# A change to a kernel

A Trainium2 kernel in raw Bass. Each change is traced through the code before it is run; then its result is given, and at the end why.

## The inputs

The reference program's inputs, by name, type and shape:

~~~text
L0_attn_x: float32 [8, 256, 128]
L0_attn_Wq: float32 [128, 128]
L0_attn_bq: float32 [128]
L0_attn_Wk: float32 [128, 128]
L0_attn_bk: float32 [128]
L0_attn_Wv: float32 [128, 128]
L0_attn_bv: float32 [128]
L0_attn_Wo: float32 [128, 128]
L0_attn_bo: float32 [128]
L0_ffn_router_w: float32 [8, 128]
L0_ffn_router_bias: float32 [8]
L0_ffn_sw1: float32 [128, 256]
L0_ffn_sw3: float32 [128, 256]
L0_ffn_sw2: float32 [256, 128]
L0_ffn_ew1: float32 [8, 128, 128]
L0_ffn_ew2: float32 [8, 128, 128]
~~~

## The kernel

This version passes the check below. Parts that the changes do not touch are left out, as marked.

~~~python
from contextlib import ExitStack
import numpy as np
import concourse.bass as bass
from concourse import mybir
F32 = mybir.dt.float32
F32R = mybir.dt.float32r
ALU = mybir.AluOpType
ACT = mybir.ActivationFunctionType
AX = mybir.AxisListType
P = 128
NB, S = 8, 256
H, HD = 16, 8
TOK = NB * S
NTILE = TOK // P
GT = 512
NG = TOK // GT
TPG = GT // P
QT = S // P
NAB, NPAIR = 2, 8
HPS = 4
SPB = H // HPS
NSTEP = NB * SPB
NRING = 2
NMAX = 3
LEAD = 6
NSLOT = 4
NE = 8
PIECES = 16
NSH = 2
NHB = 3
VW = HD + 1
ROW0 = HD * NAB
ZERO_ROW = 96
SCALE = float(np.float32(1.0) / np.sqrt(np.float32(HD)))
EPS = 1e-5
SPLIT = 512 + NE * P + 256
W1, W3, E1, W2, E2, RW = 0, 256, 512, 512 + NE * P, 512 + NE * P + 256, 512 + 2 * NE * P + 256
WCOLS = RW + NE
def build_layer(nc, x, w_attn, b_rows, w_ffn, out):
    ctx = ExitStack()
    with ctx:
        def sb(name, shape, dt=F32):
            return ctx.enter_context(nc.sbuf_tensor(name, shape, dt))
        def sem(name):
            return ctx.enter_context(nc.semaphore(name))
        gate_dram = nc.dram_tensor("gate_scratch", (NE, TOK), F32, kind="Internal").ap()
        wa_all = sb("wa", [P, 4 * P + 3])
        wa = wa_all[:, 0:4 * P].rearrange("p (w d) -> p w d", w=4)
        bqkv = wa_all[:, 4 * P:]
        brow = sb("brow", [P, P + NE])
        bo_all = sb("bo_all", [P, P])
        wf = sb("wf", [P, RW])
        rw = sb("rw", [P, NE])
        wf_hi = sb("wf_hi", [P, RW], F32R)
        rw_parts = sb("rw_parts", [P, 2, NE], F32R)
        ident = sb("ident", [P, P])
        earlier = sb("earlier", [P, NE, NE])
        minus_half = sb("minus_half", [P, TPG])
        zero_col = sb("zero_col", [P, 1])
        one_rows = sb("one_rows", [2, 1, S], F32R)
        xs = sb("xs", [P, NTILE, P])
# ... lines 62 to 67 left out
        qstack = sb("qstack", [P, NSLOT, NPAIR, S], F32R)
        kstack = sb("kstack", [P, NSLOT, NAB, NPAIR, S], F32R)
# ... lines 70 to 93 left out
        picked = sb("picked", [P, TPG, NE])
        den = sb("den", [P, TPG])
        den_ok = sb("den_ok", [P, TPG])
        den_inv = sb("den_inv", [P, TPG])
        equal_share = sb("equal_share", [P, TPG])
        comb = sb("comb", [P, TPG, NE])
        comb_t = sb("comb_t", [NE, 2, S])
        sh_hi = kstack[:, 0, :, :, :].rearrange("p a r q -> p (a r q)").rearrange("p (j t) -> p j t", j=NSH)
        sh_lo = kstack[:, 1, :, :, :].rearrange("p a r q -> p (a r q)").rearrange("p (j t) -> p j t", j=NSH)
        gates = [kstack[:, 2 + i, :, :, :].rearrange("p a r q -> p (a r q)").rearrange("p (e t) -> p e t", e=NE).bitcast(F32)
                 for i in range(2)]
        ffn = probs_mem[:, :].rearrange("p (n t) -> p n t", n=8)
        act_out, hid, acc_t = ffn[:, 0:2, :], ffn[:, 2:2 + NHB, :], ffn[:, 5, :]
        res2 = ffn[:, 6, :].rearrange("p (t d) -> p t d", t=TPG)
        stats2 = ffn[:, 7, 0:6 * TPG].rearrange("p (t n) -> p t n", t=TPG)
        mv2 = ffn[:, 7, 64:64 + 2 * TPG].rearrange("p (t n) -> p t n", t=TPG)
        rstd2 = ffn[:, 7, 128:128 + TPG]
        ring = [ctx.enter_context(nc.psum_tensor(f"ring{i}", [P, 512], F32)) for i in range(NRING)]
        max_bank = [ctx.enter_context(nc.psum_tensor(f"max_bank{i}", [P, 512], F32)) for i in range(NMAX)]
        pv_bank = ctx.enter_context(nc.psum_tensor("pv_bank", [P, 512], F32))
        misc_bank = [ctx.enter_context(nc.psum_tensor(f"misc_bank{i}", [P, 512], F32)) for i in range(2)]
        pro_bank = ring + misc_bank
        shared_bank = [max_bank[0:2], ring[0:2]]
# ... lines 117 to 120 left out
        ident_set, rows_set, zero_set, earlier_set = sem("ident_set"), sem("rows_set"), sem("zero_set"), sem("earlier_set")
# ... lines 122 to 126 left out
        first_q_loaded = sem("first_q_loaded")
        ones_loaded = [sem(f"ones_loaded{i}") for i in range(NSLOT)]
        stack_loaded = [sem(f"stack_loaded{i}") for i in range(NSLOT)]
        shift_loaded = [sem(f"shift_loaded{i}") for i in range(2)]
        max_scores, max_taken, top_split = sem("max_scores"), sem("max_taken"), sem("top_split")
        scores_made, probs_made, pv_made, pv_taken = sem("scores_made"), sem("probs_made"), sem("pv_made"), sem("pv_taken")
        misc_made, misc_act, misc_dve = sem("misc_made"), sem("misc_act"), sem("misc_dve")
        dve_chain, pool_chain = sem("dve_chain"), sem("pool_chain")
        xb_made, stats_made, rstd_made, y_made, yt_hi_made = (
            sem("xb_made"), sem("stats_made"), sem("rstd_made"), sem("y_made"), sem("yt_hi_made"))
        route_dve, route_pool = sem("route_dve"), sem("route_pool")
        gate_stored, gates_loaded = (
            [sem(f"{n}{i}") for i in range(2)] for n in ("gate_stored", "gates_loaded"))
        rw_split, w_hi_made, w_split = sem("rw_split"), sem("w_hi_made"), sem("w_split")
        up_made, act_made, hid_made, hi_made, down_made = (
            sem("up_made"), sem("act_made"), sem("hid_made"), sem("hi_made"), sem("down_made"))
        lo_made = [sem("lo_made_even"), sem("lo_made_odd")]
        acc_taken, fin_made, fin_stats, fin_rstd, fin_out = (
            sem("acc_taken"), sem("fin_made"), sem("fin_stats"), sem("fin_rstd"), sem("fin_out"))
        out_stored = sem("out_stored")
        UP0 = NSTEP
        EX0 = UP0 + NG * NSH
        NEX = NG * NE
        NHID = NG * NSH + NEX
        LAG = 2
        LAST = EX0 + NEX + LAG + 9
        HALVES = [(t, half) for t in range(-LEAD, LAST) for half in range(2)]
        jobs = {h: [] for h in HALVES}
        PRO = [(k, g) for g in range(NG) for k in ("xT", "k", "q", "v")] + [("bo", 0)]
# ... lines 156 to 158 left out
        PRE = 10
        for n in range(PRE, len(PRO)):
            jobs[(n - PRE + 1) // 2 - LEAD, (n - PRE + 1) % 2].append(("project", n))
        for b in range(NB):
            jobs[SPB * b - 2, 0].append(("shift", b))
            first = SPB * (b + 1)
            when = {"norm": 2, "attT": 3, "wo": 4, "y": 5, "yT": 7}
            if b == NB - 1:
                when = {"norm": 1, "attT": 3, "wo": 5, "y": 9, "yT": 11}
            for kind, half_tick in when.items():
                jobs[first + half_tick // 2, half_tick % 2].append((kind, b))
            late = b // 2 == NG - 1
            router = 2 * EX0 if late else 2 * first + (9 if b < 2 else 8)
            jobs[router // 2, router % 2].append(("router", b))
            if b % 2:
                for kind, n in (("route0", 1), ("sig", 2), ("route1", 3), ("route2", 4), ("route3", 6),
                                ("rank", 8), ("route4", 9), ("den", 10), ("route5", 11)):
                    n = router + n * (2 if late else 1)
                    jobs[n // 2, n % 2].append((kind, b // 2))
                comb_tick = {NG - 1: EX0 + 16, NG - 2: EX0 + 1}.get(b // 2, router // 2 + 7)
                for i in range(2):
                    jobs[comb_tick, i].append(("combT", b - 1 + i))
        for g in range(NG):
            jobs[max(UP0 + 1, EX0 + NE * (g - 1)), 1].append(("load gates", g))
        for n in range(NG * NSH):
            jobs[UP0 + n, 1].append(("hidden", n))
        for m in range(NEX):
            jobs[EX0 + m, 0].append(("hidden", NG * NSH + m))
            jobs[EX0 + m + LAG, 1].append(("down", m))
            if m % NE == NE - 1:
                g = m // NE
                for kind, i in (("accT", 0), ("finT", 1), ("rstd2", 2), ("norm2", 7)):
                    jobs[EX0 + m + LAG + 1 + i, 0].append((kind, g))
        def step(t):
            return 0 <= t < NSTEP
        PRO_TAKER = {(k, g): "dve" if k == "bo" or k in ("q", "k") and g < 2 else "act" for k, g in PRO}
        PRO_READ = {"act": pro_act, "dve": pro_dve}
        pro_taken = {u: sum(PRO_TAKER[w] == PRO_TAKER[u] for w in PRO[:n + 1]) for n, u in enumerate(PRO)}
        hi_order = [u for u in PRO if u[0] in ("q", "k")]
        def wait_pro(eng, u):
            eng.wait_ge(PRO_READ[PRO_TAKER[u]], pro_taken[u])
        def wait_hi(eng, u):
            eng.wait_ge(qk_hi_made, hi_order.index(u) + 1)
        TAKER = {"shift": "act", "norm": "dve",
                 "attT": "act", "wo": "dve", "yT": "dve", "router": "act", "combT": "act"}
        MISC_READ = {"act": misc_act, "dve": misc_dve}
# ... lines 205 to 207 left out
        def heads_of(i):
            n, k = divmod(i % SPB, 2)
            return [(n, 2 * j + k) for j in range(HPS)]
        def misc_of(u):
            return misc_bank[made[u] % 2]
        def wait_taken(eng, u):
            eng.wait_ge(MISC_READ[TAKER[u[0]]], taken[u])
        def wait_parts(eng, i, g, lo):
            u = ("qk"[i], g)
            if not lo:
                wait_hi(eng, u)
            elif g < 2:
                wait_pro(eng, u)
            else:
                eng.wait_ge(qk_lo_made, hi_order.index(u) - 3)
        def wait_stack(eng, b):
            s = b % NSLOT
            eng.wait_ge(stack_loaded[s], 16 * (9 * (b // NSLOT + 1) + 2 * (b // NSLOT) - (3 if s == 0 else 0)))
            if b == 0:
                eng.wait_ge(first_q_loaded, 16 * 3)
        def link(eng, chain, count, ins):
            count[0] += 1
            ins.then_inc(chain, 1)
            eng.wait_ge(chain, count[0])
        def hidden_parts(n):
            g, j = divmod(n, NSH)
            return sh_hi[:, j, tokens(g)], sh_lo[:, j, tokens(g)]
        def lo_by_dve(n):
            return n % 2 == 0 or n == NG * NSH - 1
        def tokens(g):
            return slice(g * GT, (g + 1) * GT)
        def tiles(g):
            return slice(g * TPG, (g + 1) * TPG)
        def stack_q(eng, b):
            g, t0 = b // 2, b % 2 * S
            eng.wait_ge(q_cleared[b % NSLOT], 1)
            for i, part in enumerate((0, 0, 1)):
                wait_parts(eng, 0, g, part)
                r = 32 * i + ROW0
                eng.dma_start(qstack[r:r + NAB * HD, b % NSLOT, :, :].bitcast(F32),
                              parts[g][:, 0, part, t0:t0 + S].bitcast(F32)).then_inc(
                                  stack_loaded[b % NSLOT] if b else first_q_loaded, 16)
        block = ctx.enter_context(nc.Block())
        @block.sync
        def _(sp):
            xg = x.rearrange("b (t p) d -> p (b t) d", p=P)
            outg = out.rearrange("b (t p) d -> p (b t) d", p=P)
            sp.dma_start(xs[:, tiles(0), :], xg[:, tiles(0), :]).then_inc(x_loaded[0], 16)
            for g in range(1, NG):
                sp.dma_start(xs[:, tiles(g), :], xg[:, tiles(g), :]).then_inc(x_loaded[g], 16)
            sp.dma_start(brow[:, :], b_rows.to_broadcast([P, P + NE])).then_inc(brow_loaded, 16)
            def move(dst, src):
                return sp.dma_start(dst.bitcast(F32), src.bitcast(F32))
            def ones(b):
                sp.wait_ge(rows_set, 1)
                sp.wait_ge(k_cleared[b], 1)
                for ab in range(NAB):
                    move(kstack[32 * ab:32 * ab + 2, b, ab, :, :],
                         one_rows[:, :, :].to_broadcast([2, NPAIR, S])).then_inc(ones_loaded[b], 16)
            def stack(b):
                s, g, t0 = b % NSLOT, b // 2, (b % 2) * S
                if b < NSLOT:
                    ones(b)
                else:
                    sp.wait_ge(scores_made, 4 * SPB * (b - NSLOT + 1))
                    for r in (0, 32):
                        move(qstack[r:r + 2, s, :, :], kstack[ZERO_ROW:ZERO_ROW + 2, s, 0, :, :]).then_inc(stack_loaded[s], 16)
                for i, part in ((0, 0), (2, 0), (1, 1)):
                    wait_parts(sp, 1, g, part)
                    for ab in range(NAB):
                        r = 32 * i + ROW0 + HD * ab
                        move(kstack[r:r + HD, s, ab, :, :],
                             parts[g][64 * ab:64 * ab + 64, 1, part, t0:t0 + S]).then_inc(stack_loaded[s], 16)
                if b:
                    stack_q(sp, b)
            def load_gates(g):
                if g < 2:
                    sp.wait_ge(scores_made, 4 * NSTEP)
                else:
                    sp.wait_ge(hid_made, NG * NSH + NE * (g - 1))
                for i in range(2):
                    sp.wait_ge(gate_stored[i], 16 * (g + 1))
                src = gate_dram.rearrange("(o e) t -> o e t", o=1)[:, :, tokens(g)]
                sp.dma_start(gates[g % 2], src.to_broadcast([P, NE, GT])).then_inc(gates_loaded[g % 2], 16)
            for b in range(3):
                stack(b)
            for tick, half in HALVES:
                for kind, b in jobs[tick, half]:
                    if kind == "shift":
                        wait_taken(sp, (kind, b))
                        for ab in range(NAB):
                            move(qstack[32 * ab:32 * ab + 2, b % NSLOT, :, :],
                                 top_rows[16 * ab:16 * ab + 16, b % 2, :]).then_inc(shift_loaded[b % 2], 16)
                        if b == 0:
                            stack(3)
                    if kind == "combT":
                        wait_taken(sp, (kind, b))
                        sp.dma_start(gate_dram[:, b * S:(b + 1) * S], comb_t[:, b % 2, :]).then_inc(gate_stored[b % 2], 16)
                    if kind == "norm2":
                        sp.wait_ge(fin_out, b + 1)
                        sp.dma_start(outg[:, tiles(b), :], xs[:, tiles(b), :]).then_inc(out_stored, 16)
                    if kind == "load gates":
                        load_gates(b)
                if half and step(tick) and tick % SPB == 3 and tick // SPB + NSLOT < NB:
                    stack(tick // SPB + NSLOT)
                    if tick // SPB + NSLOT == NB - 1:
                        for b in (NB - 2, NB - 1):
                            wait_stack(sp, b)
                        sp.dma_start(wf[:, :], w_ffn[:, 0:RW]).then_inc(wf_loaded, 16)
            sp.wait_ge(out_stored, 16 * NG)
        @block.gpsimd
        def _(pool):
            cnt = [0]
            def chain(ins):
                link(pool, pool_chain, cnt, ins)
            chain(pool.memset(ident[:, :], 0.0))
            pool.affine_select(out=ident[:, :], in_=ident[:, :], compare_op=ALU.not_equal, fill=1.0, base=0,
                               pattern=[[-1, P]], channel_multiplier=1).then_inc(ident_set, 1)
            pool.memset(one_rows[:, :, :].bitcast(F32), 1.0).then_inc(rows_set, 1)
            def clear(s):
                pool.memset(kstack[:, s, :, :, :].bitcast(F32), 0.0).then_inc(k_cleared[s], 1)
                pool.memset(qstack[:, s, :, :].bitcast(F32), 0.0).then_inc(q_cleared[s], 1)
            clear(2)
            stack_q(pool, 0)
# ... lines 332 to 348 left out
            for g in range(NG):
                pool.tensor_tensor(xs[:, tiles(g), :], xs[:, tiles(g), :],
                                   bo_all[:, None, :].to_broadcast([P, TPG, P]), ALU.add).then_inc(xb_made, 1)
            cuts = [slice(c, c + SPLIT // PIECES) for c in range(0, SPLIT, SPLIT // PIECES)]
            assert cuts[-1].stop == SPLIT
            for tick, half in HALVES:
                piece = 2 * (tick - SPB * (NSLOT + 1)) + half
                if 0 <= piece < PIECES:
# ... lines 357 to 360 left out
                    c = cuts[piece]
                    pool.tensor_scalar(wf_hi[:, c], wf[:, c], 1.0, None, ALU.mult).then_inc(w_hi_made, 1)
                    pool.wait_ge(w_hi_made, piece + 1)
                    pool.tensor_tensor(wf_lo[:, c], wf[:, c], wf_hi[:, c].bitcast(F32), ALU.subtract).then_inc(w_split, 1)
                for kind, n in jobs[tick, half]:
                    if kind == "wo":
                        pool.wait_ge(stats_made, n + 1)
                        chain(pool.tensor_scalar(rstd1[:, :], mv1[:, :, 1], EPS, None, ALU.add))
                        pool.tensor_tensor(rstd1[:, :], rstd1[:, :], minus_half[:, 0:QT], ALU.pow).then_inc(rstd_made, 1)
                    if kind == "rstd2":
                        pool.wait_ge(fin_stats, n + 1)
                        chain(pool.tensor_scalar(rstd2, mv2[:, :, 1], EPS, None, ALU.add))
                        pool.tensor_tensor(rstd2, rstd2, minus_half[:, :], ALU.pow).then_inc(fin_rstd, 1)
                    if kind == "route0":
                        wait_taken(pool, ("router", 2 * n + 1))
                        pool.tensor_scalar(expl[:, :, :], expl[:, :, :], 1.0, None, ALU.add).then_inc(route_pool, 1)
                    if kind == "route1":
                        pool.wait_ge(route_dve, 3 * n + 1)
                        chain(pool.tensor_tensor(sel[:, :, :], sig[:, :, :],
                                                 brow[:, None, P:].to_broadcast([P, TPG, NE]), ALU.add))
                        for t in range(TPG):
                            ins = pool.tensor_tensor(diff[:, t, :, :], sel[:, t, None, :].to_broadcast([P, NE, NE]),
                                                     sel[:, t, :, None].to_broadcast([P, NE, NE]), ALU.subtract)
                        chain(ins)
                    if kind == "route2":
# ... lines 386 to 389 left out
                    if kind == "route3":
# ... lines 391 to 393 left out
                        pool.tensor_tensor(diff[:, :, :, :], diff[:, :, :, :], tie[:, :, :, :],
                                           ALU.add).then_inc(route_pool, 1)
                    if kind == "route4":
                        pool.wait_ge(route_dve, 3 * n + 2)
                        chain(pool.tensor_scalar(mask[:, :, :], rank[:, :, :], 1.5, None, ALU.is_lt))
                        pool.tensor_tensor(picked[:, :, :], mask[:, :, :], sig[:, :, :], ALU.mult).then_inc(route_pool, 1)
                    if kind == "route5":
# ... lines 401 to 408 left out
                        if n:
                            pool.wait_ge(misc_made, made["combT", 2 * n - 1])
                        pool.tensor_tensor(comb[:, :, :], picked[:, :, :], mask[:, :, :], ALU.add).then_inc(route_pool, 1)
                    if kind == "hidden" and n < NG * NSH and not lo_by_dve(n):
                        pool.wait_ge(hi_made, n + 1)
# ... lines 414 to 416 left out
        def _(act):
            act.dma_start(wa_all[:, :], w_attn).then_inc(wa_loaded, 16)
            act.dma_start(rw[:, :], w_ffn[:, RW:]).then_inc(rw_loaded, 16)
            def take_projection(n):
                kind, g = PRO[n]
                bank = pro_bank[n % len(pro_bank)]
                if kind == "bo":
                    return
                act.wait_ge(pro_made, n + 1)
                if kind == "xT":
                    nc.scalar.copy(xt[:, g, :], bank[:, :]).then_inc(pro_act, 1)
                elif kind == "v":
                    nc.scalar.copy(v_parts[:, g * TPG * H // 2:(g + 1) * TPG * H // 2, 0:3:2, 0:HD],
                                   bank[:, :].rearrange("p (n k d) -> p n k d", k=2, d=HD)).then_inc(pro_act, 1)
                else:
                    i = "qk".index(kind)
                    if n == 1:
                        act.wait_ge(wa_loaded, 16)
                    nc.scalar.activation(parts[g][:, i, 0, :], bank[:, :], ACT.Identity,
                                         bias=bqkv[:, i:i + 1]).then_inc(qk_hi_made, 1)
# ... lines 437 to 439 left out
            def hi_part(n):
                act.wait_ge(hid_made, n + 1)
                nc.scalar.copy(hidden_parts(n)[0], hid[:, n % NHB, :]).then_inc(hi_made, 1)
            for n in range(PRE):
                take_projection(n)
            for tick, half in HALVES:
                for c in (2 * half, 2 * half + 1):
                    if step(tick):
                        k = 4 * tick + c
                        act.wait_ge(scores_made, k + 1)
                        if tick >= 2:
                            act.wait_ge(pv_made, tick - 1)
                        if k == 4:
                            act.wait_ge(qk_lo_made, 4)
                        nc.scalar.activation(probs[:, k // 2 % 4, c % 2 * 512:(c % 2 + 1) * 512], ring[k % NRING][:, :],
                                             ACT.Exp, scale=SCALE).then_inc(probs_made, 1)
                    if c == 2 and step(tick - 1) and tick % 2 == 0:
                        i = tick - 1
                        act.wait_ge(pv_made, i + 1)
                        nc.scalar.copy(att_raw[:, i // SPB % 2, i % SPB // 2, :], pv_bank[:, 0:S]).then_inc(pv_taken, 1)
                for kind, b in jobs[tick, half]:
                    if TAKER.get(kind) == "act" or kind == "yT":
                        act.wait_ge(misc_made, made[kind, b])
                    if kind == "project":
                        take_projection(b)
                    if kind in TAKER:
                        misc = misc_of((kind, b))
                    if kind == "shift":
                        if b >= 2:
                            act.wait_ge(shift_loaded[b % 2], 32 * (b // 2))
                        nc.scalar.copy(top_rows[:, b % 2, :], misc[0:NAB * 2 * NPAIR, 0:S]).then_inc(misc_act, 1)
                    if kind == "attT":
                        nc.scalar.copy(att_t[:, :], misc[:, 0:S]).then_inc(misc_act, 1)
                    if kind == "yT":
                        nc.scalar.copy(yt_hi[:, b * S:(b + 1) * S], misc[:, 0:S]).then_inc(yt_hi_made, 1)
                    if kind == "router":
                        if b % 2 == 0 and b:
                            act.wait_ge(route_dve, 3 * (b // 2) - 2)
                        nc.scalar.activation(expl[:, QT * (b % 2):QT * (b % 2) + QT, :],
                                             misc[:, 0:QT * NE].rearrange("p (t e) -> p t e", e=NE), ACT.Exp,
                                             scale=-1.0).then_inc(misc_act, 1)
                    if kind == "combT":
                        if b >= 2:
                            act.wait_ge(gate_stored[b % 2], 16 * (b // 2))
                        nc.scalar.copy(comb_t[:, b % 2, :], misc[0:NE, 0:S]).then_inc(misc_act, 1)
                    if kind == "hidden":
                        act.wait_ge(up_made, b + 1)
                        if b >= 2:
                            act.wait_ge(hid_made, b - 1)
                        if b < NG * NSH:
                            nc.scalar.activation(act_out[:, b % 2, :], shared_bank[b % 2][0][:, :], ACT.Silu).then_inc(act_made, 1)
                        else:
                            nc.scalar.activation(act_out[:, b % 2, :], expert_bank[(b - NG * NSH) % 3][:, :], ACT.Gelu).then_inc(act_made, 1)
                        if 0 < b <= NG * NSH:
                            hi_part(b - 1)
                    if kind == "accT":
                        act.wait_ge(down_made, NE * (b + 1))
                        if b:
                            act.wait_ge(fin_made, b)
                        nc.scalar.copy(acc_t, max_bank[b % 2][:, :]).then_inc(acc_taken, 1)
        @block.vector
        def _(dve):
            cnt = [0]
            def chain(ins):
                link(dve, dve_chain, cnt, ins)
            dve.memset(zero_col[:, :], 0.0).then_inc(zero_set, 1)
            dve.wait_ge(zero_set, 1)
            def clear(tile, n, cleared):
                dve.tensor_copy(tile, zero_col[:, :].to_broadcast([P, n])).then_inc(cleared, 1)
            def take_projection(n):
                kind, g = PRO[n]
# ... lines 511 to 517 left out
                if kind == "bo":
                    dve.wait_ge(brow_loaded, 16)
                    dve.wait_ge(pro_made, n + 1)
                    dve.tensor_tensor(bo_all[:, :], bank[:, 0:P], brow[:, 0:P], ALU.add).then_inc(pro_dve, 1)
            for s in range(2):
                clear(kstack[:, s, :, :, :].rearrange("p a r q -> p (a r q)"), NAB * NPAIR * S, k_cleared[s])
                clear(qstack[:, s, :, :].rearrange("p r q -> p (r q)"), NPAIR * S, q_cleared[s])
            dve.memset(pv_bank[:, :], 0.0).then_inc(pv_cleared, 1)
            def lo_part(n):
                dve.wait_ge(hi_made, n + 1)
                hi, lo = hidden_parts(n)
                dve.tensor_tensor(lo, hid[:, n % NHB, :], hi.bitcast(F32), ALU.subtract).then_inc(lo_made[n % 2], 1)
# ... lines 530 to 532 left out
            for tick, half in HALVES:
                if step(tick + LEAD):
# ... lines 535 to 538 left out
                    for c in range(2):
# ... lines 540 to 542 left out
                        dve.tensor_reduce(top[:, half, h:h + 3:2], max_bank[n % NMAX][:, :].rearrange("p (h k) -> p h k", h=2),
                                          AX.X, ALU.max).then_inc(max_taken, 1)
                    if half and i % SPB == SPB - 1:
                        dve.wait_ge(max_taken, 4 * (i + 1))
# ... lines 547 to 553 left out
                for kind, b in jobs[tick, half]:
# ... lines 555 to 566 left out
                    if kind == "wo":
# ... lines 568 to 571 left out
                        dve.tensor_tensor(res1[:, :, :], misc[:, 0:S].rearrange("p (t d) -> p t d", t=QT),
                                          xs[:, QT * b:QT * b + QT, :], ALU.add).then_inc(misc_dve, 1)
                        wait_taken(dve, (kind, b))
                        for t in range(QT):
# ... lines 576 to 593 left out
                    if kind == "rank":
                        dve.wait_ge(route_pool, 4 * b + 2)
                        dve.tensor_reduce(rank[:, :, :], diff[:, :, :, :], AX.X, ALU.add).then_inc(route_dve, 1)
                    if kind == "den":
                        dve.wait_ge(route_pool, 4 * b + 3)
# ... lines 599 to 601 left out
                    if kind == "hidden":
                        dve.wait_ge(act_made, b + 1)
                        n = b - NHB
                        if 0 <= n < NG * NSH:
                            dve.wait_ge(lo_made[n % 2], n // 2 + 1)
                        m = b - NG * NSH
                        if m >= NHB:
                            dve.wait_ge(down_made, m - NHB + 1)
                        if m >= 0:
                            dve.wait_ge(gates_loaded[m // NE % 2], 16 * (m // NE // 2 + 1))
                        other = shared_bank[b % 2][1][:, :] if m < 0 else gates[m // NE % 2][:, m % NE, :]
                        dve.tensor_tensor(hid[:, b % NHB, :], act_out[:, b % 2, :], other, ALU.mult).then_inc(hid_made, 1)
                        if 0 < b <= NG * NSH and lo_by_dve(b - 1):
                            lo_part(b - 1)
                    if kind == "finT":
                        dve.wait_ge(fin_made, b + 1)
                        if b:
                            dve.wait_ge(fin_out, b)
                        chain(dve.tensor_tensor(res2, pv_bank[:, :].rearrange("p (t d) -> p t d", t=TPG),
                                                xs[:, tiles(b), :], ALU.add))
                        for t in range(TPG):
                            ins = dve.bn_stats(stats2[:, t, :], res2[:, t, :])
                        chain(ins)
                        for t in range(TPG):
                            ins = dve.bn_aggr(mv2[:, t, :], stats2[:, t, :])
                        ins.then_inc(fin_stats, 1)
                    if kind == "norm2":
                        dve.wait_ge(fin_rstd, b + 1)
                        for t in range(TPG):
                            ins = dve.tensor_scalar(xs[:, b * TPG + t, :], res2[:, t, :], mv2[:, t, 0:1],
                                                    rstd2[:, t:t + 1], ALU.subtract, ALU.mult)
                        ins.then_inc(fin_out, 1)
        @block.tensor
        def _(pe):
            mm = nc.tensor.matmul
            def project(n):
                kind, g = PRO[n]
                bank = pro_bank[n % len(pro_bank)]
                if n >= len(pro_bank):
                    wait_pro(pe, PRO[n - len(pro_bank)])
                if kind == "xT":
                    pe.wait_ge(x_loaded[g], 16)
# ... lines 644 to 655 left out
                ins.then_inc(pro_made, 1)
            def three(out_ap, w_hi, w_lo, m_hi, m_lo, first, last):
                mm(out_ap, w_lo, m_hi, start=first, stop=False)
                mm(out_ap, w_hi, m_lo, start=False, stop=False)
                return mm(out_ap, w_hi, m_hi, start=False, stop=last)
# ... lines 661 to 674 left out
            def scores(i, c):
                b, heads = i // SPB, heads_of(i)
                s, k, kt = b % NSLOT, 4 * i + c, c // 2
                if i % SPB == 0 and c == 0:
                    pe.wait_ge(shift_loaded[b % 2], 32 * (b // 2 + 1))
                if k >= NRING:
                    pe.wait_ge(probs_made, k - NRING + 1)
                for j in range(2):
                    ab, r = heads[2 * (c % 2) + j]
                    ins = mm(ring[k % NRING][:, j * S:(j + 1) * S], kstack[:, s, ab, r, kt * P:(kt + 1) * P],
                             qstack[:, s, r, :], start=True, stop=True)
                ins.then_inc(scores_made, 1)
            def times_v(i, kt):
                b, (n, k) = i // SPB, divmod(i % SPB, 2)
# ... lines 689 to 704 left out
            for tick, half in HALVES:
# ... lines 706 to 712 left out
                for kind, b in jobs[tick, half]:
# ... lines 714 to 765 left out
                    if kind == "hidden" and b < NG * NSH:
                        g, j = divmod(b, NSH)
                        if b == 0:
                            pe.wait_ge(max_taken, 4 * NSTEP)
                            pe.wait_ge(w_split, PIECES)
                        elif b == 1:
                            pe.wait_ge(probs_made, 4 * NSTEP)
                        else:
                            pe.wait_ge(hid_made, b - 1)
                        wait_taken(pe, ("yT", 2 * g + 1))
                        for n, w in enumerate((W1, W3)):
# ... lines 777 to 780 left out
                    if kind == "hidden" and b >= NG * NSH:
                        m = b - NG * NSH
                        g, e = divmod(m, NE)
                        if m in (1, 2):
                            pe.wait_ge(hid_made, NG * NSH)
                        if m >= 3:
                            pe.wait_ge(act_made, b - 2)
# ... lines 788 to 790 left out
                    if kind == "down":
                        g, e = divmod(b, NE)
                        acc = max_bank[g % 2][:, :]
                        if e == 0:
                            pe.wait_ge(hid_made, NG * NSH - 1)
                            if g >= 2:
                                pe.wait_ge(acc_taken, g - 1)
                            for j in range(NSH):
                                pe.wait_ge(lo_made[j], g + 1)
                                c = slice(W2 + j * P, W2 + (j + 1) * P)
                                three(acc, wf_hi[:, c], wf_lo[:, c], sh_hi[:, j, tokens(g)], sh_lo[:, j, tokens(g)],
                                      j == 0, False)
                        n = NG * NSH + b
                        pe.wait_ge(hid_made, n + 1)
                        mm(acc, wf[:, E2 + e * P:E2 + (e + 1) * P], hid[:, n % NHB, :], start=False,
                           stop=e == NE - 1).then_inc(down_made, 1)
                    if kind == "finT":
                        pe.wait_ge(acc_taken, b + 1)
                        if b:
                            pe.wait_ge(fin_stats, b)
                        for t in range(TPG):
                            ins = nc.tensor.transpose(pv_bank[:, t * P:(t + 1) * P], acc_t[:, t * P:(t + 1) * P], ident[:, :])
                        ins.then_inc(fin_made, 1)
_ARGS = ("x", "w_attn", "b_rows", "w_ffn")
def lay_out(i):
    def by_ab_d_pair(w):
        return w.reshape(-1, NAB, NPAIR, HD).transpose(0, 1, 3, 2).reshape(w.shape)
    wq, wk = (by_ab_d_pair(np.asarray(i[f"L0_attn_W{n}"])) for n in "qk")
    biases = [by_ab_d_pair(np.asarray(i[f"L0_attn_b{n}"])[None]).T for n in "qk"] + [np.asarray(i["L0_attn_bv"])[:, None]]
    w_attn = np.concatenate([wq, wk, np.asarray(i["L0_attn_Wv"]), np.asarray(i["L0_attn_Wo"])] + biases, axis=1)
    b_rows = np.concatenate([np.asarray(i["L0_attn_bo"]), np.asarray(i["L0_ffn_router_bias"])])[None]
    rows = lambda w: np.asarray(w).transpose(1, 0, 2).reshape(P, -1)
    w_ffn = np.concatenate([np.asarray(i["L0_ffn_sw1"]), np.asarray(i["L0_ffn_sw3"]), rows(i["L0_ffn_ew1"]),
                            rows(np.asarray(i["L0_ffn_sw2"]).reshape(NSH, P, P)), rows(i["L0_ffn_ew2"]),
                            np.asarray(i["L0_ffn_router_w"]).T], axis=1)
    return dict(zip(_ARGS, (np.asarray(i["L0_attn_x"]), w_attn, b_rows, w_ffn)))
def kernel(**inputs):
    import concourse.bacc as _bacc
    from concourse.bass_utils import run_bass_kernel_spmd as _run
    nc = _bacc.Bacc("TRN2", target_bir_lowering=False, num_devices=1)
    arrays = {f"{n}_dram": np.ascontiguousarray(a) for n, a in lay_out(inputs).items()}
    args = [nc.dram_tensor(n, a.shape, mybir.dt.from_np(a.dtype), kind="ExternalInput").ap() for n, a in arrays.items()]
    args.append(nc.dram_tensor("out_dram", (NB, S, P), F32, kind="ExternalOutput").ap())
    build_layer(nc, *args)
    return _run(nc, [arrays], core_ids=[0]).results[0]["out_dram"]
~~~

## The check

Each version is built for the chip and then run in the instruction-level simulator with its race detector on. The run must end, and the outputs must be finite and agree with the reference within bounds. A version can fail by a data race, a semaphore race, a deadlock, NaN or inf, wrong values, a read of memory that it has not written, or a refusal by the build. The simulator fills memory that was never written with NaN and refuses most reads of bytes that still belong to an earlier tile. The race detector takes semaphore waits and drains, with what follows from them, as order. Queue order serves between TensorE's matmuls and transposes, except in the row-tile case below; on another engine it does not order a compute instruction's write after an earlier compute instruction's read, whatever the distance. It also counts as data races, when nothing orders them, two engines on one PSUM bank and 32-partition quadrant, reads included; two matmuls from different row tiles of one tiling mode into one bank and quadrant; and two Pool instructions in which different Q7 cores both read or both write the same 16 partitions, the cores being counted from each operand's start partition. A wait on an engine's compute instruction covers its earlier compute instructions. Most reads of SBUF or PSUM bytes last written under another tensor's name are refused, padding included.

## Change 1, to the kernel above

~~~diff
--- before.py
+++ after.py
@@ -43,7 +43,7 @@
             return ctx.enter_context(nc.sbuf_tensor(name, shape, dt))
         def sem(name):
             return ctx.enter_context(nc.semaphore(name))
-        gate_dram = nc.dram_tensor("gate_scratch", (NE, TOK), F32, kind="Internal").ap()
+        gate_dram = nc.dram_tensor("gate_scratch", (NG, NE, GT), F32, kind="Internal").ap()
         wa_all = sb("wa", [P, 4 * P + 3])
         wa = wa_all[:, 0:4 * P].rearrange("p (w d) -> p w d", w=4)
         bqkv = wa_all[:, 4 * P:]
@@ -100,8 +100,8 @@
         comb_t = sb("comb_t", [NE, 2, S])
         sh_hi = kstack[:, 0, :, :, :].rearrange("p a r q -> p (a r q)").rearrange("p (j t) -> p j t", j=NSH)
         sh_lo = kstack[:, 1, :, :, :].rearrange("p a r q -> p (a r q)").rearrange("p (j t) -> p j t", j=NSH)
-        gates = [kstack[:, 2 + i, :, :, :].rearrange("p a r q -> p (a r q)").rearrange("p (e t) -> p e t", e=NE).bitcast(F32)
-                 for i in range(2)]
+        gates = [kstack[:, 2 + i, :, :, :].rearrange("p a r q -> p (a r q)").bitcast(F32) for i in range(2)]
+        gates += [qstack[:, 2 * i:2 * i + 2, :, :].rearrange("p s r q -> p (s r q)").bitcast(F32) for i in range(2)]
         ffn = probs_mem[:, :].rearrange("p (n t) -> p n t", n=8)
         act_out, hid, acc_t = ffn[:, 0:2, :], ffn[:, 2:2 + NHB, :], ffn[:, 5, :]
         res2 = ffn[:, 6, :].rearrange("p (t d) -> p t d", t=TPG)
@@ -135,8 +135,8 @@
         xb_made, stats_made, rstd_made, y_made, yt_hi_made = (
             sem("xb_made"), sem("stats_made"), sem("rstd_made"), sem("y_made"), sem("yt_hi_made"))
         route_dve, route_pool = sem("route_dve"), sem("route_pool")
-        gate_stored, gates_loaded = (
-            [sem(f"{n}{i}") for i in range(2)] for n in ("gate_stored", "gates_loaded"))
+        gate_stored = [sem(f"gate_stored{i}") for i in range(2)]
+        gates_loaded = [sem(f"gates_loaded{g}") for g in range(NG)]
         rw_split, w_hi_made, w_split = sem("rw_split"), sem("w_hi_made"), sem("w_split")
         up_made, act_made, hid_made, hi_made, down_made = (
             sem("up_made"), sem("act_made"), sem("hid_made"), sem("hi_made"), sem("down_made"))
@@ -168,18 +168,19 @@
             for kind, half_tick in when.items():
                 jobs[first + half_tick // 2, half_tick % 2].append((kind, b))
             late = b // 2 == NG - 1
-            router = 2 * EX0 if late else 2 * first + (9 if b < 2 else 8)
+            router = 2 * (UP0 + 6) if late else 2 * first + (9 if b < 2 else 8)
             jobs[router // 2, router % 2].append(("router", b))
             if b % 2:
                 for kind, n in (("route0", 1), ("sig", 2), ("route1", 3), ("route2", 4), ("route3", 6),
                                 ("rank", 8), ("route4", 9), ("den", 10), ("route5", 11)):
-                    n = router + n * (2 if late else 1)
+                    n = router + n
                     jobs[n // 2, n % 2].append((kind, b // 2))
-                comb_tick = {NG - 1: EX0 + 16, NG - 2: EX0 + 1}.get(b // 2, router // 2 + 7)
+                comb_tick = {NG - 1: UP0 + 13, NG - 2: UP0 + 4}.get(b // 2, router // 2 + 7)
                 for i in range(2):
                     jobs[comb_tick, i].append(("combT", b - 1 + i))
+        FIN = [(g, 0, TPG) for g in range(NG - 1)] + [(NG - 1, t, t + TPG // 2) for t in (0, TPG // 2)]
         for g in range(NG):
-            jobs[max(UP0 + 1, EX0 + NE * (g - 1)), 1].append(("load gates", g))
+            jobs[UP0 + (1, 2, 6, 14)[g], 1].append(("load gates", g))
         for n in range(NG * NSH):
             jobs[UP0 + n, 1].append(("hidden", n))
         for m in range(NEX):
@@ -188,7 +189,9 @@
             if m % NE == NE - 1:
                 g = m // NE
                 for kind, i in (("accT", 0), ("finT", 1), ("rstd2", 2), ("norm2", 7)):
-                    jobs[EX0 + m + LAG + 1 + i, 0].append((kind, g))
+                    for f, (group, t0, t1) in enumerate(FIN):
+                        if group == g:
+                            jobs[EX0 + m + LAG + 1 + i, 0].append((kind, f))
         def step(t):
             return 0 <= t < NSTEP
         PRO_TAKER = {(k, g): "dve" if k == "bo" or k in ("q", "k") and g < 2 else "act" for k, g in PRO}
@@ -281,14 +284,11 @@
                 if b:
                     stack_q(sp, b)
             def load_gates(g):
-                if g < 2:
-                    sp.wait_ge(scores_made, 4 * NSTEP)
-                else:
-                    sp.wait_ge(hid_made, NG * NSH + NE * (g - 1))
+                sp.wait_ge(scores_made, 4 * NSTEP)
                 for i in range(2):
                     sp.wait_ge(gate_stored[i], 16 * (g + 1))
-                src = gate_dram.rearrange("(o e) t -> o e t", o=1)[:, :, tokens(g)]
-                sp.dma_start(gates[g % 2], src.to_broadcast([P, NE, GT])).then_inc(gates_loaded[g % 2], 16)
+                src = gate_dram.rearrange("(o g) e t -> o g (e t)", o=1)[:, g, :]
+                sp.dma_start(gates[g], src.to_broadcast([P, NE * GT])).then_inc(gates_loaded[g], 16)
             for b in range(3):
                 stack(b)
             for tick, half in HALVES:
@@ -302,10 +302,12 @@
                             stack(3)
                     if kind == "combT":
                         wait_taken(sp, (kind, b))
-                        sp.dma_start(gate_dram[:, b * S:(b + 1) * S], comb_t[:, b % 2, :]).then_inc(gate_stored[b % 2], 16)
+                        sp.dma_start(gate_dram[b // 2, :, b % 2 * S:(b % 2 + 1) * S], comb_t[:, b % 2, :]).then_inc(gate_stored[b % 2], 16)
                     if kind == "norm2":
                         sp.wait_ge(fin_out, b + 1)
-                        sp.dma_start(outg[:, tiles(b), :], xs[:, tiles(b), :]).then_inc(out_stored, 16)
+                        g, t0, t1 = FIN[b]
+                        t = slice(g * TPG + t0, g * TPG + t1)
+                        sp.dma_start(outg[:, t, :], xs[:, t, :]).then_inc(out_stored, 16)
                     if kind == "load gates":
                         load_gates(b)
                 if half and step(tick) and tick % SPB == 3 and tick // SPB + NSLOT < NB:
@@ -314,7 +316,7 @@
                         for b in (NB - 2, NB - 1):
                             wait_stack(sp, b)
                         sp.dma_start(wf[:, :], w_ffn[:, 0:RW]).then_inc(wf_loaded, 16)
-            sp.wait_ge(out_stored, 16 * NG)
+            sp.wait_ge(out_stored, 16 * len(FIN))
         @block.gpsimd
         def _(pool):
             cnt = [0]
@@ -369,8 +371,9 @@
                         pool.tensor_tensor(rstd1[:, :], rstd1[:, :], minus_half[:, 0:QT], ALU.pow).then_inc(rstd_made, 1)
                     if kind == "rstd2":
                         pool.wait_ge(fin_stats, n + 1)
-                        chain(pool.tensor_scalar(rstd2, mv2[:, :, 1], EPS, None, ALU.add))
-                        pool.tensor_tensor(rstd2, rstd2, minus_half[:, :], ALU.pow).then_inc(fin_rstd, 1)
+                        t = slice(*FIN[n][1:])
+                        chain(pool.tensor_scalar(rstd2[:, t], mv2[:, t, 1], EPS, None, ALU.add))
+                        pool.tensor_tensor(rstd2[:, t], rstd2[:, t], minus_half[:, t], ALU.pow).then_inc(fin_rstd, 1)
                     if kind == "route0":
                         wait_taken(pool, ("router", 2 * n + 1))
                         pool.tensor_scalar(expl[:, :, :], expl[:, :, :], 1.0, None, ALU.add).then_inc(route_pool, 1)
@@ -493,10 +496,13 @@
                         if 0 < b <= NG * NSH:
                             hi_part(b - 1)
                     if kind == "accT":
-                        act.wait_ge(down_made, NE * (b + 1))
-                        if b:
-                            act.wait_ge(fin_made, b)
-                        nc.scalar.copy(acc_t, max_bank[b % 2][:, :]).then_inc(acc_taken, 1)
+                        g, t0, t1 = FIN[b]
+                        if t0 == 0:
+                            act.wait_ge(down_made, NE * (g + 1))
+                            if g:
+                                act.wait_ge(fin_made, g)
+                        c = slice(t0 * P, t1 * P)
+                        nc.scalar.copy(acc_t[:, c], max_bank[g % 2][:, c]).then_inc(acc_taken, 1)
         @block.vector
         def _(dve):
             cnt = [0]
@@ -608,27 +614,29 @@
                         if m >= NHB:
                             dve.wait_ge(down_made, m - NHB + 1)
                         if m >= 0:
-                            dve.wait_ge(gates_loaded[m // NE % 2], 16 * (m // NE // 2 + 1))
-                        other = shared_bank[b % 2][1][:, :] if m < 0 else gates[m // NE % 2][:, m % NE, :]
+                            dve.wait_ge(gates_loaded[m // NE], 16)
+                        other = shared_bank[b % 2][1][:, :] if m < 0 else gates[m // NE][:, m % NE * GT:(m % NE + 1) * GT]
                         dve.tensor_tensor(hid[:, b % NHB, :], act_out[:, b % 2, :], other, ALU.mult).then_inc(hid_made, 1)
                         if 0 < b <= NG * NSH and lo_by_dve(b - 1):
                             lo_part(b - 1)
                     if kind == "finT":
+                        g, t0, t1 = FIN[b]
                         dve.wait_ge(fin_made, b + 1)
-                        if b:
-                            dve.wait_ge(fin_out, b)
-                        chain(dve.tensor_tensor(res2, pv_bank[:, :].rearrange("p (t d) -> p t d", t=TPG),
-                                                xs[:, tiles(b), :], ALU.add))
-                        for t in range(TPG):
+                        if g and t0 == 0:
+                            dve.wait_ge(fin_out, g)
+                        chain(dve.tensor_tensor(res2[:, t0:t1, :], pv_bank[:, t0 * P:t1 * P].rearrange("p (t d) -> p t d", d=P),
+                                                xs[:, g * TPG + t0:g * TPG + t1, :], ALU.add))
+                        for t in range(t0, t1):
                             ins = dve.bn_stats(stats2[:, t, :], res2[:, t, :])
                         chain(ins)
-                        for t in range(TPG):
+                        for t in range(t0, t1):
                             ins = dve.bn_aggr(mv2[:, t, :], stats2[:, t, :])
                         ins.then_inc(fin_stats, 1)
                     if kind == "norm2":
+                        g, t0, t1 = FIN[b]
                         dve.wait_ge(fin_rstd, b + 1)
-                        for t in range(TPG):
-                            ins = dve.tensor_scalar(xs[:, b * TPG + t, :], res2[:, t, :], mv2[:, t, 0:1],
+                        for t in range(t0, t1):
+                            ins = dve.tensor_scalar(xs[:, g * TPG + t, :], res2[:, t, :], mv2[:, t, 0:1],
                                                     rstd2[:, t:t + 1], ALU.subtract, ALU.mult)
                         ins.then_inc(fin_out, 1)
         @block.tensor
@@ -805,10 +813,11 @@
                         mm(acc, wf[:, E2 + e * P:E2 + (e + 1) * P], hid[:, n % NHB, :], start=False,
                            stop=e == NE - 1).then_inc(down_made, 1)
                     if kind == "finT":
+                        g, t0, t1 = FIN[b]
                         pe.wait_ge(acc_taken, b + 1)
-                        if b:
-                            pe.wait_ge(fin_stats, b)
-                        for t in range(TPG):
+                        if g and t0 == 0:
+                            pe.wait_ge(fin_stats, g)
+                        for t in range(t0, t1):
                             ins = nc.tensor.transpose(pv_bank[:, t * P:(t + 1) * P], acc_t[:, t * P:(t + 1) * P], ident[:, :])
                         ins.then_inc(fin_made, 1)
 _ARGS = ("x", "w_attn", "b_rows", "w_ffn")
~~~

### Trace

1. The diff, hunk by hunk.
   - `gate_dram` becomes (NG, NE, GT).
   - `gates` becomes four flat views: kstack slots 2 and 3, then qstack slots 0:2 and 2:4.
   - `gates_loaded` becomes one semaphore per group; `gate_stored` stays two.
   - The late router moves to `UP0 + 6` with spacing 1; the last two `comb_tick` values move.
   - `FIN` is new; the load-gates ticks become `UP0 + (1, 2, 6, 14)`; the accT, finT, rstd2 and norm2 jobs are queued per FIN entry.
   - `load_gates` loses its `hid_made` wait; its source and destination are flat.
   - The combT store is re-indexed, the output store uses FIN ranges, and the final wait is `16 * len(FIN)`.
   - Pool rstd2, ACT accT, DVE finT and norm2, and PE finT take FIN ranges (acc_t, max_bank, pv_bank, res2, mv2, rstd2, xs); DVE hidden waits for `gates_loaded[m // NE]` and reads the flat `gates[m // NE]`.

2. Gate shapes. A kstack slot holds 2\*8\*256 = 4096 elements and two qstack slots hold 2\*8\*256 = 4096; NE\*GT = 8\*512 = 4096. Each is contiguous within a partition. The store for b=5 goes to `gate_dram[2, :, 256:512]`, and g=2 reads `[2]` as e\*512+t. DVE reads `m % NE * GT`, the same layout. The shapes agree.

3. Does a gate load overwrite a live stack? `sp.wait_ge(scores_made, 4 * NSTEP)` is 128, the last scores matmul, so PE has read all of qstack and kstack. The writers of those slots (clears, stack DMAs, shift DMAs) were waited on by PE before the scores. sh_hi and sh_lo use kstack slots 0 and 1, which no gate view touches. The removed `hid_made` wait protected reuse of `gates[g % 2]`; with four buffers each is written once. The names stay kstack and qstack. Closed by the 128 wait.

4. Semaphores for gates. `gates_loaded[g]` gets one increment of 16, and DVE waits for 16. `gate_stored[i]` gets one store per batch of its parity; ACT waits `16 * (b // 2)` before reusing comb_t. For g=2, SP waits for 48 on both, covering b=0,2,4 and b=1,3,5. This also orders DRAM write before read.

5. Schedule numbers: NSTEP=32, UP0=32, EX0=40, NEX=32. For b=7, first=32 and yT is at half tick 11, so tick 37 half 1. The router for 6 and 7 is at tick 38 half 0, after yT. For group 3: route0 at half tick 77, sig 78, route1 79, route2 80, route3 82, rank 84, route4 85, den 86, route5 87 (tick 43 half 1). combT is at tick 45 and load gates 3 at (46, 1); its first use is m=24 at tick 64. Group 2: b=5, router 56, route5 67 (tick 33 half 1), combT at tick 36, load at (38, 1), first use at tick 56. Groups 0 and 1 load at ticks 33 and 34, after their combT jobs (the latest at tick 27).

6. Could the moved jobs form a cycle? At Pool, the lo part for n=5 sits at (37, 1) and waits for `hi_made` 6, made by ACT in hidden 6 at (38, 1), which needs `up_made` 7 and `hid_made` 6 from DVE hidden 5 at (37, 1). None of these needs Pool's route0 at (38, 1). ACT's router at (38, 0) waits for its PE matmul, whose y data comes from tick 37. DVE rank at (42, 0) waits for `route_pool` 14, from Pool at (41, 0). DVE hidden 11 at (43, 0) waits for `down_made` 1, from PE at (42, 1). PE combT at 45 needs route5 at 43. Every printed edge points backwards. The generic made and taken tables are partly left out, so misc bank reuse in the new order is judged only by the printed waits.

7. Router buffers in the moved order: `expl` for b=6 waits for `route_dve` 7, group 2's sig. `comb` for n=3 waits for `misc_made` of combT 5, at tick 36, before route5 at 43. Both close.

8. FIN = (0,0,4), (1,0,4), (2,0,4), (3,0,2), (3,2,4). For the last group m=31: accT for f=3 and f=4 is in jobs[74, 0], finT in [75, 0], rstd2 in [76, 0], norm2 in [81, 0]. LAST = 40+32+2+9 = 83, so all are inside HALVES. Output stores number 5, and the last wait is 80.

9. ACT accT: f=3 waits for `down_made` 32 and `fin_made` 3, then copies max_bank[1] columns 0:256 and raises `acc_taken` to 4. f=4 has `t0` = 2, takes no wait, copies columns 256:512 and raises it to 5. PE has finished its writes to that bank by `down_made` 32. No PSUM trouble on max_bank[1].

10. Group change on pv_bank. PE f=1 waits for `fin_stats` 1, f=2 for 2, and f=3 for 3. Each covers DVE's earlier read of pv_bank, since the statistics are chained behind the add. Those boundaries are closed.

11. Question: what orders PE's f=4 transposes against DVE's f=3 read? PE f=3: `pe.wait_ge(acc_taken, b + 1)` at 4, `fin_stats` 3, transposes into pv_bank columns 0:256, `fin_made` 4. PE f=4: `acc_taken` 5; `if g and t0 == 0` is false because t0=2; transposes into columns 256:512. DVE f=3: `fin_made` 4, then `tensor_tensor` reads `pv_bank[:, 0:256]` over all 128 partitions.

12. Following possible indirect order: `acc_taken` 5 comes from ACT, whose f=4 copy waits for nothing after `fin_made` 3. So ACT does not carry DVE's f=3 read back to PE. DVE's read starts once `fin_made` is 4, the very moment at which PE goes on to f=4. Nothing makes DVE wait for `fin_made` 5 before that read either. The two are unordered in both directions.

13. The columns are disjoint, but the Trainium skill's PSUM page says collisions go by bank and 32-partition quadrant, whatever the address, and that a TensorE write with a VectorE access to one raises PSUM_COLLISION. pv_bank is one 512-column fp32 bank and both accesses span all four quadrants. The check counts this as a data race.

14. Remaining tail pieces: Pool rstd2 and mv2 slices [0:2] and [2:4] are disjoint between f=3 and f=4, each gated by `fin_stats` 4 or 5. DVE norm2 waits for `fin_rstd`. The res2 and xs ranges are disjoint, and `fin_out` 3 precedes f=3. The output DMA for f=3 waits for `fin_out` 4. No other fault shows.

15. Weighing: the gate relocation holds through `scores_made` 128 and the routing move has no cycle in the printed lines. The split tail drops the only PE-after-DVE wait between its two halves, leaving an unordered bank conflict on pv_bank that any schedule carries. The forecast is a data race in the last group's finT.

Verdict before the run: it fails with a data race (chance of passing: 4 in 100).

### Result

The version failed with a data race.

~~~text
PsumBankConflict: PSUM bank conflict (core 0): DVE READ(pv_bank) and the earlier PE WRITE(pv_bank) both use PSUM bank 5, partitions 0-31, and nothing orders them: the earlier instruction is PE instruction #1185 and engine DVE is only synchronized with PE instructions through #1183.
Prior Instruction I-3807 :  PE Matmult out=[dt.float32@pv_bank_set+384:[[512, 128], [1, 128]]] in=[dt.float32@ident_set:[[128, 128], [1, 128]], dt.float32@probs_mem_set+2944:[[4096, 128], [1, 128]]] start_tensor_calc=True stop_tensor_calc=True is_transpose=True tile_size=(128, 128) tile_position=(0, 0)  update:S[fin_made]++1
Current Instruction I-1995 : DVE TensorTensor wait:S[fin_out]>=3 out=[dt.float32@probs_mem_set+3072:[[4096, 128], [1, 256]]] in=[dt.float32@pv_bank_set:[[512, 128], [1, 256]], dt.float32@xs_set+1536:[[2048, 128], [1, 256]]] op=AluOpType.add  update:S[dve_chain]++1
~~~

## Trying a fix

Steps 11 to 13 found this fault. PE #1185, writing `pv_bank` +384, is the f=4 transpose of t=3; DVE's synchronization through #1183 is `fin_made` 4; its read of 256 columns, with `xs` +1536, is f=3's add. PE needs `fin_stats` 4 before f=4.

~~~diff
--- before.py
+++ after.py
@@ -816,6 +816,6 @@
                         g, t0, t1 = FIN[b]
                         pe.wait_ge(acc_taken, b + 1)
-                        if g and t0 == 0:
-                            pe.wait_ge(fin_stats, g)
+                        if b:
+                            pe.wait_ge(fin_stats, b)
                         for t in range(t0, t1):
                             ins = nc.tensor.transpose(pv_bank[:, t * P:(t + 1) * P], acc_t[:, t * P:(t + 1) * P], ident[:, :])
~~~

For f=1 to 3 the wait is unchanged, since b equals g. For f=4 it becomes `fin_stats` 4, raised after DVE's chained f=3 read. That DVE job needs only `fin_made` 4 and `fin_out` 3, so no cycle arises, and `fin_stats` 5 comes after the wait. The run had already reached the last tail; the remaining risk is a fault behind it or wrong values from the moved gates. Chance of passing: 93 in 100.

The patched version passed the check.

The pass confirms that the new wait closes the race and that the moved gates give values within bounds; the patched version was not run on a chip. The patch cures the fault. `fin_stats` also covers the first half's `bn_stats` and `bn_aggr`, which do not read `pv_bank`, so it gives up the overlap of the second half's transposes with the first half's add and statistics. ACT's split copies, and the Pool, `norm2` and output halves, stay.

## Why change 1 failed

The rule that decides the case is in the Trainium skill's PSUM page: two engines must be kept apart by bank and 32-partition quadrant, so disjoint columns are no protection.

Before the change one job per group held all four transposes, with `pe.wait_ge(fin_stats, b)` before the next, so no TensorE write to `pv_bank` could follow an unfinished DVE read.

On a chip an overlap in time raises `PSUM_COLLISION` and can return wrong reads, by the skill page; this was not run.

The trace in hindsight. The forecast was right. Steps 11 to 13 decided it, and they hold. One sentence of step 6 is false: not every printed edge points backwards. The step's own first example, Pool's lo part for n=5 at (37, 1), waits for `hi_made` 6, which ACT makes later, at (38, 1). It closes no cycle there, because what ACT needs for it does not depend on Pool's later jobs, so the forecast is untouched. Step 6 also rested partly on left-out lines, among them the `made` and `taken` tables and PE's combT. The patched version keeps the gate views, the four `gates_loaded` semaphores and the earlier routing unchanged, so its pass settles those doubts for the check, though not for the chip.

To carry over. When a tail job on one PSUM bank is split into column halves, check that the second half's TensorE write is ordered against the other engine's read of the first half, or that the halves sit in different banks. Disjoint columns do not help, and a wait guarded by `t0 == 0` comes before the first half's transposes, so it does not cover the other engine's read of them.
